# A change to a kernel

A Trainium2 kernel in raw Bass. Each change is traced through the code before it is run; then its result is given, and at the end why.

## The inputs

From the reference program:

~~~python
kernel_name = 'mk_gps_d2_gnn_r32_e562d3'
~~~

The reference program's inputs, by name, type and shape:

~~~text
x: float32 [625, 256]
src: int32 [20000]
dst: int32 [20000]
L0_gnn_W_l: float32 [256, 256]
L0_gnn_W_r: float32 [256, 256]
L0_gnn_att: float32 [4, 64]
L0_gnn_bias: float32 [256]
L0_gnn_gamma: float32 [256]
L0_gnn_beta: float32 [256]
L0_mix_ln1_g: float32 [256]
L0_mix_ln1_b: float32 [256]
L0_mix_Wx: float32 [256, 256]
L0_mix_bx: float32 [256]
L0_mix_Wq: float32 [32, 4]
L0_mix_Wk: float32 [32, 4]
L0_mix_Wv: float32 [32, 32]
L0_mix_Wo: float32 [256, 256]
L0_mix_bo: float32 [256]
L0_mix_ln2_g: float32 [256]
L0_mix_ln2_b: float32 [256]
L0_mix_W1: float32 [256, 1024]
L0_mix_b1: float32 [1024]
L0_mix_W2: float32 [1024, 256]
L0_mix_b2: float32 [256]
L0_ffn_gate_w: float32 [256, 16]
L0_ffn_gate_b: float32 [16]
L0_ffn_w1: float32 [16, 256, 512]
L0_ffn_w2: float32 [16, 256, 512]
L0_ffn_w3: float32 [16, 512, 256]
L1_gnn_Wq: float32 [256, 256]
L1_gnn_bq: float32 [256]
L1_gnn_Wk: float32 [256, 256]
L1_gnn_bk: float32 [256]
L1_gnn_Wv: float32 [256, 256]
L1_gnn_bv: float32 [256]
L1_gnn_Wskip: float32 [256, 256]
L1_gnn_bskip: float32 [256]
L1_gnn_Wgate: float32 [1, 768]
L1_gnn_bgate: float32 [1]
L1_gnn_ln_w: float32 [256]
L1_gnn_ln_b: float32 [256]
L1_gnn_prelu_a: float32 []
L1_mix_kln_weight: float32 [8, 1, 32]
L1_mix_kln_bias: float32 [8, 1, 32]
L1_mix_vln_weight: float32 [8, 1, 32]
L1_mix_vln_bias: float32 [8, 1, 32]
L1_ffn_ln1_w: float32 [256]
L1_ffn_ln2_w: float32 [256]
L1_ffn_wq: float32 [256, 256]
L1_ffn_wk: float32 [128, 256]
L1_ffn_wv: float32 [128, 256]
L1_ffn_wo: float32 [256, 256]
L1_ffn_router_w: float32 [8, 256]
L1_ffn_w1: float32 [8, 682, 256]
L1_ffn_w2: float32 [8, 256, 682]
L1_ffn_w3: float32 [8, 682, 256]
~~~

## The kernel

This version passes the check below. Parts that the changes do not touch are left out, as marked.

~~~python
from contextlib import ExitStack
import numpy as np
import concourse.bass as bass
from concourse import mybir
ALU = mybir.AluOpType
ACT = mybir.ActivationFunctionType
AX = mybir.AxisListType
F32 = mybir.dt.float32
BF16 = mybir.dt.bfloat16
FP16 = mybir.dt.float16
I32 = mybir.dt.int32
U32 = mybir.dt.uint32
N, D, E = 625, 256, 20000
P, T = 125, 5
K2 = D // 128
CHUNKS = [(0, 375, (0, 1, 2)), (375, 250, (3, 4))]
H = 4
HD = D // H
# ... lines 19 to 21 left out
NBLK = 8
DH = D // NBLK
# ... lines 24 to 29 left out
BANKS = 8
VW = 96
# ... lines 32 to 54 left out
SLOTS = 128
# ... lines 56 to 74 left out
class Chain:
    def __init__(self, eng, sem, base=0):
        self.eng, self.sem, self.base, self.n = eng, sem, base, 0
    def note(self, ins):
        self.n += 1
        return ins.then_inc(self.sem, 1)
    def fence(self):
        self.eng.wait_ge(self.sem, self.base + self.n)
    def link(self, ins):
        self.note(ins)
        self.fence()
ARENA = 18436
def build(nc, x_in, src_in, dst_in, vec0_in, vec1_in, fb_in, w0_in, w1_in, w2_in, mixw_in, exp0_in, exp0o_in,
          exp1_in, exp1o_in, exp1r_in, rope_in, out):
    ctx = ExitStack()
    with ctx:
        sems = {}
        def sem(name):
            if name not in sems:
                sems[name] = ctx.enter_context(nc.semaphore(name))
            return sems[name]
# ... lines 96 to 102 left out
        vec = sb("vec", [P, V_SIZE])
# ... lines 104 to 114 left out
        x, xn, ta, tb, tc, td, te = (sb(n, [P, T, D]) for n in ("x", "xn", "ta", "tb", "tc", "td", "te"))
        xlr = sb("xlr", [P, T, 2 * D])
        fa, fb_, fc, fd = (sb(n, [128, K2, N]) for n in ("fa", "fb", "fc", "fd"))
        kvbd = sb("kvbd", [NBLK * KR, D])
        ckv = sb("ckv", [128, K2, 128])
        stats, mv, rstd = sb("stats", [P, T, 6]), sb("mv", [P, T, 2]), sb("rstd", [P, T])
        hstat = sb("hstat", [P, 4, T * NBLK])
# ... lines 122 to 136 left out
        before = sb("before", [P, P], BF16)
# ... lines 138 to 144 left out
        gpart, gate = sb("gpart", [P, 3, T]), sb("gate", [P, T])
# ... lines 146 to 153 left out
        nmask = sb("nmask", [P, T, N], BF16)
# ... lines 155 to 192 left out
        banks = [ctx.enter_context(nc.psum_tensor(f"bank{b}", [128, 512], F32)) for b in range(BANKS)]
        full = [sem(f"full{b}") for b in range(BANKS)]
        free = [sem(f"free{b}") for b in range(BANKS)]
# ... lines 196 to 198 left out
        ticket = {}
        def V(layer, name):
            i = VECS[layer].index(name) * D
            return vec[:, i:i + D].unsqueeze(1).to_broadcast([P, T, D])
        def Vt(layer, name, width=D):
            i = VECS[layer].index(name) * D
            return vec[:, i:i + width]
# ... lines 206 to 208 left out
        def got(eng, name):
            b, n, _ = ticket[name if isinstance(name, tuple) else (name,)]
            eng.wait_ge(full[b], n)
            return banks[b], free[b]
        def read_out(eng, *key):
            last = {}
            for name, (b, _, n) in ticket.items():
                if name[:len(key)] == key:
                    last[b] = max(last.get(b, 0), n)
            assert last, key
            for b, n in last.items():
                eng.wait_ge(free[b], n)
# ... lines 221 to 224 left out
        all_tiles = lambda m: T
# ... lines 226 to 242 left out
        def _(pe):
            def group(name):
                b = ring["at"] % ring["n"]
                ring["at"] += 1
                return bank_for(name, b)
            def bank_for(name, b):
                if uses[b]:
                    pe.wait_ge(free[b], uses[b])
# ... lines 251 to 254 left out
            def all_free():
                for b in range(BANKS):
                    pe.wait_ge(free[b], uses[b])
            def to_fm(name, src):
                for k in range(K2):
                    for c, (off, w, tiles) in enumerate(CHUNKS):
                        bank, done = group((name, k, c))
                        for t in tiles:
                            mm = pe.transpose(bank[:, t * P - off:t * P - off + P],
                                              src[:, t, k * 128:(k + 1) * 128], ident[0:P, 0:P])
                        mm.then_inc(done, 1)
            def linear_tm(name, f, rhs, width, ks=K2):
                for t in range(T):
                    bank, done = group((name, t))
                    for k in range(ks):
                        mm = pe.matmul(bank[0:P, 0:width], f[:, k, t * P:(t + 1) * P], rhs(k),
                                       start=(k == 0), stop=(k == ks - 1))
                    mm.then_inc(done, 1)
            def linear_fm(name, f, weights, m_tiles, ks=K2):
                for m in range(m_tiles):
                    for c, (off, w, _) in enumerate(CHUNKS):
                        bank, done = group((name, m, c))
                        for k in range(ks):
                            mm = pe.matmul(bank[:, 0:w], W(weights, k)[:, m * 128:(m + 1) * 128],
                                           f[:, k, off:off + w], start=(k == 0), stop=(k == ks - 1))
                        mm.then_inc(done, 1)
# ... lines 281 to 293 left out
            for t in range(T):
                bank, done = group(("qv", t))
                for k in range(K2):
                    mm = pe.matmul(bank[0:P, k * 144:k * 144 + 144], fc[:, k, t * P:(t + 1) * P],
                                   mixw[:, :, :].rearrange("p a b -> p (a b)"), start=True, stop=True)
                mm.then_inc(done, 1)
            for c, (off, w, _) in enumerate(CHUNKS):
                bank, done = group(("kT", c))
                for k in range(K2):
                    mm = pe.matmul(bank[0:32, 0:w], mixk[:, k, :], fc[:, k, off:off + w],
                                   start=(k == 0), stop=(k == 1))
                mm.then_inc(done, 1)
            pe.wait_ge(sem("ksoft"), 1)
            bank, done = group("kN")
            for t in range(T):
                mm = pe.transpose(bank[0:P, t * 32:t * 32 + 32], fd[0:32, 0, t * P:(t + 1) * P], ident[0:32, 0:32])
            mm.then_inc(done, 1)
            pe.wait_ge(sem("qsoft"), 1)
            for c, (off, w, tiles) in enumerate(CHUNKS):
                bank, done = group(("qT", c))
                for t in tiles:
                    mm = pe.transpose(bank[0:32, t * P - off:t * P - off + P], te[:, t, 0:32], ident[0:P, 0:P])
                mm.then_inc(done, 1)
            read_out(pe, "kN")
            read_out(pe, "qv")
            bank, done = group("kv")
            for t in range(T):
                mm = pe.matmul(bank[0:32, 0:D], te[:, t, 32:64], td[:, t, :], start=(t == 0), stop=(t == T - 1))
            mm.then_inc(done, 1)
            read_out(pe, "kv")
            read_out(pe, "qT")
            for m in range(K2):
                for c, (off, w, _) in enumerate(CHUNKS):
                    bank, done = group(("qkv", m, c))
                    pe.matmul(bank[:, 0:w], kvbd[:, m * 128:(m + 1) * 128], fd[0:32, 1, off:off + w],
                              start=True, stop=True).then_inc(done, 1)
# ... lines 330 to 350 left out
            with pe.Fori(0, NG // 4) as i:
                for b in range(4):
                    s = b % 2
                    pe.wait_ge(sem("onehot"), i * 4 + (b + 1))
                    for j in range(G):
                        for m in range(T):
# ... lines 357 to 360 left out
                            mm = pe.matmul(rest, lhsT, oh[:, s, 0, j, 512:N], start=False, stop=False,
                                           skip_group_check=True)
                    mm.then_inc(sem("onehot_used"), 1)
            zeros(False).then_inc(sem("counted"), 1)
            pe.wait_ge(sem("counts_out"), 1)
            def attend(name, scores, v_rows, tiles_of):
                ring["n"] = 6
                def turn(i):
                    pe.wait_ge(sem(name + "_prob"), i + 1)
                    for c, off, w, tiles in chunks_upto(tiles_of(steps[i][0])):
                        bank, done = group((name, "pT", i, c))
                        for t in tiles:
                            mm = pe.transpose(bank[0:P, t * P - off:t * P - off + P],
                                              prob[:, i % 3, t * P:(t + 1) * P], ident[0:P, 0:P])
                        mm.then_inc(done, 1)
                def sum_v(i):
                    m, h = steps[i]
                    b = 6 + m % 2
                    if h == 0 and uses[b]:
                        pe.wait_ge(free[b], uses[b])
                    read_out(pe, name, "pT", i)
                    for t in range(tiles_of(m)):
                        mm = pe.matmul(banks[b][0:P, h * 128:h * 128 + VW], probT[:, i % 3, t * P:(t + 1) * P],
                                       v_rows(t, h), start=(t == 0), stop=(t == tiles_of(m) - 1))
                    mm.then_inc(sem(name + "_sum"), 1)
                    if h == H - 1:
                        uses[b] += 1
                        ticket[(name, "agg", m)] = (b, 0, uses[b])
                if scores:
                    scores(0, *steps[0])
                for i in range(len(steps) + 3):
                    if i + 1 < len(steps) and scores:
                        scores(i + 1, *steps[i + 1])
                    if 2 <= i < len(steps) + 2:
                        turn(i - 2)
                    if i >= 3:
                        sum_v(i - 3)
                ring["n"] = BANKS
            attend("l0", None, lambda t, h: xlr[:, t, h * HD:h * HD + VW], all_tiles)
            def experts(name, nblk, units, w_in, w_out, n_out):
                nu = len(units)
                def row_nodes(b, s):
                    pe.wait_ge(sem(name + "_sel"), b + 1)
                    after(pe, sem(name + "_ids"), b)
                    for q in range(2 * T):
                        mm = pe.matmul(banks[7][:, 0:2], sel[:, s, q, :], node_id[:, q % T, :], start=(q == 0),
                                       stop=(q == 2 * T - 1))
                    mm.then_inc(sem(name + "_nodes"), 1)
                def turn_rows(b, s):
                    pe.wait_ge(sem(f"{name}_xs{s}"), (b - s) * 8 + 16)
                    after(pe, sem(name + "_xsT"), b)
                    for k in range(K2):
                        mm = pe.transpose(banks[0][:, k * 128:(k + 1) * 128], xs[:, s, k * 128:(k + 1) * 128],
                                          ident[:, :])
                    mm.then_inc(sem(name + "_turned"), 1)
                def hidden(b, s):
                    pe.wait_ge(sem(f"{name}_in{s}"), (b - s) * 8 + 16)
                    pe.wait_ge(sem(name + "_xsT"), b + 1)
                    for j, tiles in enumerate(units):
                        buf = j if nu == 2 else s
                        after(pe, sem(name + "_mul"), b * nu + (j - 1))
                        for q in range(2):
                            for i, (m, rows) in enumerate(tiles):
                                for k in range(K2):
                                    mm = pe.matmul(banks[1 + 2 * q + buf][0:rows, i * SLOTS:(i + 1) * SLOTS],
                                                   w_in(s, q, k, m, rows), xsT[:, s, k, :],
                                                   start=(k == 0), stop=(k == 1))
                        mm.then_inc(sem(name + "_hid"), 1)
                def output(b, s):
# ... lines 430 to 433 left out
                    for m, rows in flat:
                        mm = pe.matmul(banks[5 + s][:, 0:D], hid[0:rows, s, m, :], w_out(s, m), start=(m == 0),
                                       stop=(m == len(flat) - 1))
                    mm.then_inc(sem(name + "_out"), 1)
# ... lines 438 to 451 left out
            def ranks(name, ne):
                pe.wait_ge(sem(name + "_picked"), 1)
                for what, m in (("rank", before), ("total", ones16)):
                    bank, done = group((name, what))
                    pe.matmul(bank[0:P, 0:T * NE0], m[:, :], pick16[:, :, :].rearrange("p t e -> p (t e)"),
                              start=True, stop=True).then_inc(done, 1)
            pe.wait_ge(sem("xn1"), T)
            to_fm("xnT1", xn)
            read_out(pe, "xnT1")
            linear_tm("gate0", fa, lambda k: W("gate0", k), NE0)
            ranks("e0", NE0)
            experts("e0", NBLK0, UNITS0,
                    lambda s, q, k, m, rows: exw[:, s, (q * 2 + k) * HID0 + m * HT0:(q * 2 + k) * HID0 + m * HT0 + rows],
                    lambda s, m: exo[:, s, m * D:(m + 1) * D], 1)
            pe.wait_ge(sem("xn2"), T)
            to_fm("xnT2", xn)
            read_out(pe, "xnT2")
            pe.wait_ge(sem("w1_in"), 16)
# ... lines 470 to 489 stand in the diff
            def l1_scores(i, m, h):
                k = h // 2
                for c, (off, w, _) in enumerate(CHUNKS):
                    bank, done = group(("l1", "s", i, c))
                    pe.matmul(bank[0:P, 0:w], fc[:, k, m * P:(m + 1) * P], fq[:, k, h % 2, off:off + w],
# ... lines 495 to 500 stand in the diff
            for name in ("aq", "aqr", "ak", "akr"):
                linear_fm(name, fa, name, K2)
            linear_tm("av", fa, lambda k: W("av", k), 128)
            pe.wait_ge(sem("roped"), 12)
            read_out(pe, "av")
            def l2_scores(i, m, h):
                g = h // 2
                for c, off, w, _ in chunks_upto(m + 1):
                    bank, done = group(("l2", "s", i, c))
                    pe.matmul(bank[0:P, 0:w], fq[:, g, h % 2, m * P:(m + 1) * P], fc[:, g, off:off + w],
                              start=True, stop=True).then_inc(done, 1)
            attend("l2", l2_scores, lambda t, h: td[:, t, (h // 2) * HD:(h // 2) * HD + VW], causal_tiles)
            read_out(pe, "l2", "agg")
            to_fm("yT", te)
            read_out(pe, "yT")
            linear_tm("ao", fa, lambda k: W("ao", k), D)
            pe.wait_ge(sem("flat"), 1)
            to_fm("flatT", ta)
            read_out(pe, "flatT")
            linear_tm("gate1", fa, lambda k: W("gate1", k), NE1)
# ... lines 521 to 525 left out
        def _(dve):
            own = Chain(dve, sem("dve_own"))
            v = nc.vector
            def inverse_root(dst, src, times, plus):
                n = dst.shape[1]
                val, bits, sq = root[:, 0, 0:n], root[:, 1, 0:n], root[:, 2, 0:n]
                own.link(v.tensor_scalar(val, src, times, plus, ALU.mult, ALU.add))
                own.link(v.tensor_scalar(bits.bitcast(I32), val.bitcast(I32), 1, None, ALU.logical_shift_right))
                own.link(v.tensor_scalar(dst.bitcast(I32), bits.bitcast(I32), -1.0, float(0x5F3759DF), ALU.mult,
                                         ALU.add))
                for _ in range(3):
                    own.link(v.tensor_tensor(sq, dst, dst, ALU.mult))
                    own.link(v.scalar_tensor_tensor(sq, sq, -0.5, val, ALU.mult, ALU.mult))
                    own.link(v.scalar_tensor_tensor(dst, sq, 1.5, dst, ALU.add, ALU.mult))
            def layernorm(src, dst, eps, done, stats_of=range(T)):
                for t in stats_of:
                    own.note(v.bn_stats(stats[:, t, :], src[:, t, :]))
                own.fence()
                for t in range(T):
                    own.note(v.bn_aggr(mv[:, t, :], stats[:, t, :]))
                own.fence()
                inverse_root(rstd[:, :], mv[:, :, 1], 1.0, eps)
                for t in range(T):
                    v.tensor_scalar(dst[:, t, :], src[:, t, :], mv[:, t, 0:1], rstd[:, t:t + 1], ALU.subtract,
                                    ALU.mult).then_inc(done[0], 1)
                dve.wait_ge(done[0], done[1])
            def affine(dst, layer, g, b, done):
                own.link(v.tensor_tensor(dst[:, :, :], dst[:, :, :], V(layer, g), ALU.mult))
                v.tensor_tensor(dst[:, :, :], dst[:, :, :], V(layer, b), ALU.add).then_inc(done, 1)
            def rmsnorm(src, dst, weight, junk, done):
                for t in range(T):
                    own.note(v.tensor_tensor_reduce(junk[:, t, :], src[:, t, :], src[:, t, :], 1.0 / D, 0.0, ALU.mult,
                                                    ALU.add, rsum[:, t:t + 1]))
                own.fence()
                inverse_root(rstd[:, :], rsum[:, :], 1.0, 1e-6)
                for t in range(T):
                    ins = v.scalar_tensor_tensor(dst[:, t, :], src[:, t, :], rstd[:, t:t + 1], Vt(1, weight), ALU.mult,
                                                 ALU.mult)
                ins.then_inc(done, 1)
            def from_fm(name, dst):
                for c, (off, w, _) in enumerate(CHUNKS):
                    bank, freed = got(dve, (name, 1, c))
                    v.tensor_copy(dst[:, 1, off:off + w], bank[:, 0:w]).then_inc(freed, 1)
# ... lines 569 to 572 left out
            def score_group(g, b, ch):
# ... lines 574 to 583 left out
                v.tensor_reduce(sc_ring[:, s, :, :].rearrange("p g h -> p (g h)"),
                                zl.rearrange("p (a c) -> p a c", c=HD), AX.X, ALU.add).then_inc(sem("scored"), 1)
# ... lines 586 to 604 left out
            layernorm(x, xn, 1e-5, (sem("xn0"), T))
# ... lines 606 to 614 left out
            for t in range(T):
                bank, freed = got(dve, ("lr", t))
                v.tensor_copy(xlr[:, t, :], bank[0:P, :]).then_inc(freed, 1)
            layernorm(xn, ta, 1e-5, (sem("ln1"), T))
            dve.wait_ge(sem("vec0_in"), 16)
            affine(ta, 0, "ln1_g", "ln1_b", sem("mixh"))
# ... lines 621 to 639 left out
            v.tensor_scalar(kstat[:, 1:2], kstat[:, 0:1], -1.0, None, ALU.mult).then_inc(sem("kmax"), 1)
            own.fence()
            q4 = te[:, :, 0:32].rearrange("p t (h r) -> p t h r", h=NBLK)
            qst = hstat[:, 0, :].rearrange("p (t h) -> p t h", t=T)
            qsu = hstat[:, 1, :].rearrange("p (t h) -> p t h", t=T)
            def spread(a):
                return a.unsqueeze(3).to_broadcast([P, T, NBLK, KR])
            own.link(v.tensor_reduce(qst, q4, AX.X, ALU.max))
            v.tensor_tensor(q4, q4, spread(qst), ALU.subtract).then_inc(sem("qshift"), 1)
            dve.wait_ge(sem("kexp"), 1)
            own.link(v.reciprocal(kstat[:, 0:1], kstat[:, 2:3]))
            v.tensor_scalar(fd[0:32, 0, :], fd[0:32, 0, :], kstat[:, 0:1], None, ALU.mult).then_inc(sem("ksoft"), 1)
            dve.wait_ge(sem("qexp"), 1)
            own.link(v.tensor_reduce(qst, q4, AX.X, ALU.add))
            own.link(v.reciprocal(qsu, qst))
            v.tensor_tensor(q4, q4, spread(qsu), ALU.mult).then_inc(sem("qsoft"), 1)
            score_early(1)
            bank, freed = got(dve, "kN")
            v.tensor_copy(te[:, :, 32:64], bank[0:P, 0:160].rearrange("p (t r) -> p t r", t=T))\
                .then_inc(freed, 1)
            for c, (off, w, _) in enumerate(CHUNKS):
                bank, freed = got(dve, ("qT", c))
                v.tensor_copy(fd[0:32, 1, off:off + w], bank[0:32, 0:w]).then_inc(freed, 1)
            bank, freed = got(dve, "kv")
            dve.wait_ge(sem("blocks"), 1)
            v.tensor_tensor(kvbd[:, :], bank[0:32, 0:D], block4[:, :], ALU.mult)\
                .then_inc(freed, 1)
            for c, (off, w, _) in enumerate(CHUNKS):
                bank, freed = got(dve, ("qkv", 1, c))
                v.tensor_copy(fb_[:, 1, off:off + w], bank[:, 0:w]).then_inc(freed, 1)
            for t in range(T):
                bank, freed = got(dve, ("attn", t))
                v.tensor_tensor(tb[:, t, :], bank[0:P, 0:D], tb[:, t, :], ALU.add).then_inc(freed, 1)
            read_out(dve, "attn")
            score_early(2)
            layernorm(tb, ta, 1e-5, (sem("ln2"), T))
            affine(ta, 0, "ln2_g", "ln2_b", sem("h2"))
            own.link(v.tensor_tensor(tb[:, :, :], tb[:, :, :], V(0, "b2"), ALU.add))
            from_fm("h2T", fb_)
            score_early(3, 4)
            for t in range(T):
                bank, freed = got(dve, ("m2", t))
                v.tensor_tensor(tb[:, t, :], bank[0:P, 0:D], tb[:, t, :], ALU.add).then_inc(freed, 1)
            read_out(dve, "m2")
# ... lines 684 to 688 left out
                        onehots(o + (b * per + c), c % 2)
            dve.wait_ge(sem("iotas"), 4)
            scores_and_onehots(EARLY, 4, 0, 2, early)
            with dve.Fori(0, PACED) as i:
                scores_and_onehots(i * 4 + (EARLY + 4), 4, i * 8 + 8, 2,
                                   Chain(dve, sem("edge_own"), i * (4 * EDGE_LINKS) + (EARLY + 4) * EDGE_LINKS))
            for z in range(EARLY + 4 + 4 * PACED, NG):
                score_group(z, z, Chain(dve, sem("edge_own"), z * EDGE_LINKS))
            REST = N - 512
            dve.wait_ge(sem("counted"), 1)
            dve.wait_ge(sem("zeros_out"), T * 16)
            for m in range(T):
                own.note(v.tensor_copy(cnt[:, m, 0:512], banks[m][0:P, :]))
            own.note(v.tensor_copy(cnt[:, 0:4, 512:N], banks[5][0:P, 0:4 * REST].rearrange("p (m n) -> p m n", m=4)))
            v.tensor_copy(cnt[:, 4, 512:N], banks[6][0:P, 0:REST]).then_inc(sem("counts_out"), 1)
# ... lines 704 to 710 stand in the diff
                        dve.wait_ge(sem(name + "_prob"), i - 2)
                    take_scores(i, m, h)
                    v.tensor_scalar(rneg[:, i:i + 1], rmx[:, i:i + 1], -1.0, None, ALU.mult)\
                        .then_inc(sem(name + "_max"), 1)
                def weights(i):
                    if not weigh:
                        return
                    m, h = steps[i]
                    dve.wait_ge(sem(name + "_exp"), i + 1)
                    if i >= 3:
                        read_out(dve, name, "pT", i - 3)
                    v.tensor_tensor_reduce(prob[:, i % 3, :], expd[:, i % 3, :], cnt[:, m, :], 1.0, 0.0, ALU.mult,
                                           ALU.add, rden[:, i:i + 1]).then_inc(sem(name + "_prob"), 1)
                def normalize(m):
                    cols = slice(m * H, (m + 1) * H)
                    dve.wait_ge(sem(name + "_prob"), (m + 1) * H)
                    own.link(guard(rrec[:, cols], rden[:, cols]))
                    own.link(v.reciprocal(rrec[:, cols], rrec[:, cols]))
                    dve.wait_ge(sem(name + "_sum"), (m + 1) * H)
                    b = 6 + m % 2
                    v.tensor_tensor(dst[:, m, :].rearrange("p (h c) -> p h c", h=H),
# ... lines 732 to 737 stand in the diff
                        maxima(i)
                    if i >= 2:
# ... lines 740 to 745 stand in the diff
                dve.wait_ge(sem(f"sdense{m % 2}"), 16 * (m // 2 + 1))
                v.tensor_tensor_reduce(masked[:, i % 3, :], sdense[:, m % 2, :, h], nmask[:, m, :], 1.0, -3e38,
                                       ALU.add, ALU.max, rmx[:, i:i + 1]).then_inc(sem("l0_taken"), 1)
                dve.wait_ge(sem("l0_taken"), i + 1)
            def from_banks(name, mask, scale, tiles_of):
                def take(i, m, h):
                    parts = chunks_upto(tiles_of(m))
                    for c, off, w, _ in parts:
                        bank, freed = got(dve, (name, "s", i, c))
                        v.tensor_tensor_reduce(
                            masked[:, i % 3, off:off + w], bank[0:P, 0:w], mask(m, off, w), scale, -3e38,
                            ALU.add, ALU.max, (rmx if c == 0 else rmx_a)[:, i:i + 1]).then_inc(freed, 1)
                    read_out(dve, name, "s", i)
                    if len(parts) == 2:
                        own.link(v.tensor_tensor(rmx[:, i:i + 1], rmx[:, i:i + 1], rmx_a[:, i:i + 1], ALU.max))
                return take
            attend("l0", l0_take, all_tiles, True,
                   lambda o, a: v.tensor_scalar(o, a, 1e-16, None, ALU.add), te)
            own.link(v.tensor_tensor(te[:, :, :], te[:, :, :], V(0, "g_bias"), ALU.add))
            v.tensor_scalar(tc[:, :, :], te[:, :, :], 0.0, None, ALU.min).then_inc(sem("elu_min"), 1)
            dve.wait_ge(sem("elu_exp"), 1)
            own.link(v.scalar_tensor_tensor(te[:, :, :], te[:, :, :], 0.0, tc[:, :, :], ALU.max, ALU.add))
            own.link(v.scalar_tensor_tensor(te[:, :, :], te[:, :, :], -1.0, xn[:, :, :], ALU.add, ALU.add))
            layernorm(te, ta, 1e-5, (sem("ln_g0"), T))
            affine(ta, 0, "g_gamma", "g_beta", sem("g0"))
            dve.wait_ge(sem("g0"), 1)
            own.link(v.tensor_tensor(x[:, :, :], x[:, :, :], ta[:, :, :], ALU.add))
            own.link(v.tensor_tensor(x[:, :, :], x[:, :, :], tb[:, :, :], ALU.add))
            def route(name, gate_name, ne, nblk, bias, eps):
                for t in range(T):
                    bank, freed = got(dve, (gate_name, t))
                    if bias is None:
                        ins = v.tensor_copy(lg[:, t, 0:ne], bank[0:P, 0:ne])
                    else:
                        ins = v.tensor_tensor(lg[:, t, 0:ne], bank[0:P, 0:ne], bias, ALU.add)
                    ins.then_inc(freed, 1)
                read_out(dve, gate_name)
                wide = lambda a: a[:, :].unsqueeze(2).to_broadcast([P, T, ne])
                own.link(v.tensor_reduce(rmax[:, :], lg[:, :, 0:ne], AX.X, ALU.max))
                v.tensor_tensor(lg[:, :, 0:ne], lg[:, :, 0:ne], wide(rmax), ALU.subtract)\
                    .then_inc(sem(gate_name + "_sh"), 1)
                dve.wait_ge(sem(gate_name + "_exp"), 1)
                own.link(v.tensor_reduce(rsum[:, :], pr[:, :, 0:ne], AX.X, ALU.add))
                own.link(v.reciprocal(rinv[:, :], rsum[:, :]))
                own.link(v.tensor_tensor(pr[:, :, 0:ne], pr[:, :, 0:ne], wide(rinv), ALU.mult))
                for t in range(T):
                    own.note(v.max(top8[:, t, :], pr[:, t, 0:ne]))
                own.fence()
                for t in range(T):
                    own.note(v.max_index(topi[:, t, :], top8[:, t, :], pr[:, t, 0:ne]))
                own.fence()
                own.link(v.tensor_copy(topf[:, :, :], topi[:, :, :]))
                for t in range(T):
                    for j in range(2):
                        own.note(v.tensor_scalar(pick[:, j, t, :], iota_e[:, :], topf[:, t, j:j + 1], None,
                                                 ALU.is_equal))
                own.fence()
# ... lines 803 to 832 left out
                own.link(v.tensor_tensor(rank[:, :, :], rank[:, :, :],
                                         first[:, :].unsqueeze(1).to_broadcast([P, T, NE0]), ALU.add))
                for j in range(2):
                    own.link(v.tensor_tensor(pick[:, j, :, :], pick[:, j, :, :], rank[:, :, :], ALU.mult))
                    own.link(v.tensor_reduce(slotf[:, j, :], pick[:, j, :, :], AX.X, ALU.add))
                own.note(v.tensor_copy(slot_rel[:, :], slotf[:, :, :].rearrange("p j t -> p (j t)")))
                v.tensor_copy(sloti[:, :, :], slotf[:, :, :]).then_inc(sem(name + "_slots"), 1)
                own.fence()
            def experts(name, nblk, units, then):
                nu = len(units)
                def select(b, s):
                    after(dve, sem(name + "_nodes"), b - 1)
                    after(dve, sem(name + "_shift"), b)
                    v.tensor_tensor(sel[:, s, :, :], iota_s[:, :].unsqueeze(1).to_broadcast([P, 2 * T, SLOTS]),
                                    slot_rel[:, :].unsqueeze(2).to_broadcast([P, 2 * T, SLOTS]), ALU.is_equal)\
                        .then_inc(sem(name + "_sel"), 1)
                    dve.wait_ge(sem(name + "_sel"), b + 1)
                    v.tensor_scalar(slot_rel[:, :], slot_rel[:, :], float(SLOTS), None, ALU.subtract)\
# ... lines 851 to 855 left out
                def step(b, s):
# ... lines 857 to 861 left out
                    for j, tiles in enumerate(units):
                        buf = j if nu == 2 else s
                        dve.wait_ge(sem(name + "_silu"), b * nu + (j + 1))
                        for i0, m0, n, rows in runs(tiles):
                            ins = v.tensor_tensor(hid[0:rows, s, m0:m0 + n, :],
                                                  banks[3 + buf][0:rows, i0 * SLOTS:(i0 + n) * SLOTS]
                                                  .rearrange("p (m n) -> p m n", n=SLOTS),
                                                  silu[0:rows, buf, i0:i0 + n, :], ALU.mult)
# ... lines 870 to 879 left out
                node_ids(0, 0)
                node_ids(1, 1)
                select(2, 0)
                block_steps(dve, nblk, step)
                copy_y(nblk - 1, (nblk - 1) % 2)
                for t in range(T):
                    dve.wait_ge(sem(f"{name}_back{t}"), 2 * 16)
                    for j in range(2):
                        v.scalar_tensor_tensor(x[:, t, :], yg[:, j, t, :], wtop[:, t, j:j + 1], x[:, t, :],
                                               ALU.mult, ALU.add).then_inc(sem(name + "_added"), 1)
                        dve.wait_ge(sem(name + "_added"), 2 * t + j + 1)
                    if then is not None:
                        then(t)
            layernorm(x, xn, 1e-5, (sem("xn1"), T))
            from_fm("xnT1", fa)
# ... lines 895 to 917 stand in the diff
                for rows, to in halves(1, off, w):
                    ins = v.tensor_scalar(to, bank[rows, 0:w], fbias[rows, FB_BQ + 1:FB_BQ + 2], None, ALU.add)
                ins.then_inc(freed, 1)
            for c, (off, w, _) in enumerate(CHUNKS):
# ... lines 922 to 948 stand in the diff
                                                ALU.add))
# ... lines 950 to 961 stand in the diff
            dve.wait_ge(sem("rope_in"), 16)
            for name, f in (("aq", fb_), ("ak", fc)):
                for m in range(K2):
                    for c, (off, w, _) in enumerate(CHUNKS):
                        bank, freed = got(dve, (name, m, c))
                        v.tensor_tensor(f[:, m, off:off + w], bank[:, 0:w], rope[:, 0, off:off + w],
                                        ALU.mult).then_inc(freed, 1)
                read_out(dve, name)
                for m in range(K2):
                    for c, (off, w, _) in enumerate(CHUNKS):
                        bank, freed = got(dve, (name + "r", m, c))
                        v.tensor_tensor(fd[:, m, off:off + w], bank[:, 0:w], rope[:, 1, off:off + w],
                                        ALU.mult).then_inc(freed, 1)
                        read_out(dve, name + "r", m, c)
                        for rows, to in (halves(m, off, w) if name == "aq" else [(slice(0, 128), f[:, m, off:off + w])]):
                            v.tensor_tensor(to, f[rows, m, off:off + w], fd[rows, m, off:off + w], ALU.add)\
                                .then_inc(sem("roped"), 1)
            for t in range(T):
                bank, freed = got(dve, ("av", t))
                v.tensor_copy(td[:, t, 0:128], bank[0:P, 0:128]).then_inc(freed, 1)
            attend("l2", from_banks("l2", lambda m, off, w: lower[:, (T - 1 - m) * P + off:(T - 1 - m) * P + off + w],
                                    HD ** -0.5, causal_tiles),
                   causal_tiles, False, lambda o, a: v.tensor_copy(o, a), te)
            from_fm("yT", fa)
            for t in range(T):
                bank, freed = got(dve, ("ao", t))
                v.tensor_tensor(tb[:, t, :], bank[0:P, 0:D], xn[:, t, :], ALU.add).then_inc(freed, 1)
            read_out(dve, "ao")
            rmsnorm(tb, ta, "rms2", td, sem("flat"))
            own.link(v.tensor_tensor(x[:, :, :], x[:, :, :], tb[:, :, :], ALU.add))
            from_fm("flatT", fa)
# ... lines 993 to 995 left out
        def _(act):
            a = nc.scalar
            def from_fm(name, dst):
                for c, (off, w, _) in enumerate(CHUNKS):
                    bank, freed = got(act, (name, 0, c))
                    a.activation(dst[:, 0, off:off + w], bank[:, 0:w], ACT.Copy).then_inc(freed, 1)
            def biased(name, f, bias, func=ACT.Identity, tiles=(0,)):
                for m in tiles:
                    for c, (off, w, _) in enumerate(CHUNKS):
                        bank, freed = got(act, (name, m, c))
                        a.activation(f[:, m, off:off + w], bank[:, 0:w], func, bias=fbias[:, bias + m:bias + m + 1])\
                            .then_inc(freed, 1)
            from_fm("xnT0", fa)
# ... lines 1009 to 1015 left out
            a.activation(te[:, :, 0:32], te[:, :, 0:32], ACT.Exp).then_inc(sem("qexp"), 1)
            for c, (off, w, _) in enumerate(CHUNKS):
                bank, freed = got(act, ("qkv", 0, c))
# ... lines 1019 to 1021 left out
            def attend(name, tiles_of, weigh):
                def exponentials(i):
                    w = tiles_of(steps[i][0]) * P
                    act.wait_ge(sem(name + "_max"), i + 1)
                    if weigh:
                        if i >= 3:
                            act.wait_ge(sem(name + "_prob"), i - 2)
                        a.activation(expd[:, i % 3, 0:w], masked[:, i % 3, 0:w], ACT.Exp, bias=rneg[:, i:i + 1])\
                            .then_inc(sem(name + "_exp"), 1)
                    else:
                        if i >= 3:
                            read_out(act, name, "pT", i - 3)
                        a.activation(prob[:, i % 3, 0:w], masked[:, i % 3, 0:w], ACT.Exp, bias=rneg[:, i:i + 1],
                                     accum_out=rden[:, i:i + 1]).then_inc(sem(name + "_prob"), 1)
                def turned_out(i):
                    if i >= 3:
                        act.wait_ge(sem(name + "_sum"), i - 2)
                    for c, off, w, _ in chunks_upto(tiles_of(steps[i][0])):
                        bank, freed = got(act, (name, "pT", i, c))
                        a.activation(probT[:, i % 3, off:off + w], bank[0:P, 0:w], ACT.Copy).then_inc(freed, 1)
                for i in range(len(steps) + 2):
                    if i < len(steps):
                        exponentials(i)
                    if i >= 2:
                        turned_out(i - 2)
# ... lines 1047 to 1092 left out
            attend("l1", all_tiles, True)
            act.wait_ge(sem("glogit"), 1)
# ... lines 1095 to 1103 left out
        def _(pool):
# ... lines 1105 to 1198 left out
            for q in range(2):
                p.memset(fq[(1 - q) * HD:(2 - q) * HD, :, q, :], 0.0).then_inc(sem("fq_zeros"), 1)
            choices("e1", row_tab[1], NBLK1)
        @block.sync
        def _(sp):
# ... lines 1204 to 1212 left out
            for q in range(4):
                rows = slice(32 * q, 32 * q + 32)
                sp.dma_start(mixw[rows, q, :], mixw_in[:, 0:KR + DH]).then_inc(sem("mixw_in"), 16)
                for k in range(K2):
                    at = (4 * k + q) * KR
                    sp.dma_start(mixk[rows, k, at:at + KR], mixw_in[:, KR + DH:]).then_inc(sem("mixw_in"), 16)
# ... lines 1219 to 1233 left out
            for m in range(T):
                if m >= 2:
                    sp.wait_ge(sem("l0_taken"), (m - 1) * H)
# ... lines 1237 to 1264 left out
            sp.dma_start(vec[:, 0:V_SIZE], vec1_in.partition_broadcast(P)).then_inc(sem("vec1_in"), 16)
# ... lines 1266 to 1275 left out
def kernel(**inputs):
# ... lines 1277 to 1287 left out
    l1 = [a["L1_gnn_bv"], a["L1_gnn_bskip"], a["L1_gnn_Wgate"], a["L1_gnn_ln_w"], a["L1_gnn_ln_b"],
# ... lines 1289 to 1338 left out
~~~

## The check

Each version is built for the chip and then run in the instruction-level simulator with its race detector on. The run must end, and the outputs must be finite and agree with the reference within bounds. A version can fail by a data race, a semaphore race, a deadlock, NaN or inf, wrong values, a read of memory that it has not written, or a refusal by the build. The simulator fills memory that was never written with NaN and refuses most reads of bytes that still belong to an earlier tile.

## Change 1, to the kernel above

~~~diff
--- before.py
+++ after.py
@@ -470,20 +470,6 @@
             linear_fm("gq", fa, "gq", K2)
             linear_fm("gk", fa, "gk", K2)
             linear_tm("gvs", fa, lambda k: W("gvs", k), 2 * D)
-            pe.wait_ge(sem("cmix"), 1)
-            for k in range(K2):
-                bank, done = group(("ckv", k))
-                for t in range(T):
-                    mm = pe.matmul(bank[:, 0:128], ta[:, t, k * 128:(k + 1) * 128], tb[:, t, k * 128:(k + 1) * 128],
-                                   start=(t == 0), stop=(t == T - 1))
-                mm.then_inc(done, 1)
-            read_out(pe, "ckv")
-            for t in range(T):
-                bank, done = group(("cout", t))
-                for k in range(K2):
-                    mm = pe.matmul(bank[0:P, k * 128:(k + 1) * 128], fa[:, k, t * P:(t + 1) * P], ckv[:, k, :],
-                                   start=True, stop=True)
-                mm.then_inc(done, 1)
             read_out(pe, "gq")
             read_out(pe, "gk")
             read_out(pe, "gvs")
@@ -495,6 +481,20 @@
                               start=True, stop=True).then_inc(done, 1)
             pe.wait_ge(sem("fq_zeros"), 2)
             attend("l1", l1_scores, lambda t, h: xlr[:, t, h * HD:h * HD + VW], all_tiles)
+            pe.wait_ge(sem("cmix"), 1)
+            for k in range(K2):
+                bank, done = group(("ckv", k))
+                for t in range(T):
+                    mm = pe.matmul(bank[:, 0:128], td[:, t, k * 128:(k + 1) * 128], tc[:, t, k * 128:(k + 1) * 128],
+                                   start=(t == 0), stop=(t == T - 1))
+                mm.then_inc(done, 1)
+            read_out(pe, "ckv")
+            for t in range(T):
+                bank, done = group(("cout", t))
+                for k in range(K2):
+                    mm = pe.matmul(bank[0:P, k * 128:(k + 1) * 128], fa[:, k, t * P:(t + 1) * P], ckv[:, k, :],
+                                   start=True, stop=True)
+                mm.then_inc(done, 1)
             pe.wait_ge(sem("ah"), 1)
             to_fm("ahT", ta)
             read_out(pe, "ahT")
@@ -704,7 +704,7 @@
             own.fence()
             dve.wait_ge(sem("counts_out"), 1)
             own.link(v.tensor_scalar(nmask[:, :, :], cnt[:, :, :], 0.0, -BIG, ALU.is_equal, ALU.mult))
-            def attend(name, take_scores, tiles_of, weigh, guard, dst):
+            def attend(name, take_scores, tiles_of, weigh, guard, dst, beside=None):
                 def maxima(i):
                     m, h = steps[i]
                     if not weigh and i >= 3:
@@ -732,6 +732,8 @@
                                     banks[b][0:P, :].rearrange("p (h c) -> p h c", h=H)[:, :, 0:HD],
                                     rrec[:, cols].unsqueeze(2).to_broadcast([P, H, HD]), ALU.mult)\
                         .then_inc(free[b], 1)
+                    if beside is not None:
+                        dve.wait_ge(free[b], ticket[(name, "agg", m)][2])
                 n = len(steps)
                 for i in range(n + 2):
                     if i < n:
@@ -740,6 +742,8 @@
                         weights(i - 2)
                     if i >= 7 and (i - 7) % H == 0:
                         normalize((i - 7) // H)
+                    if beside is not None:
+                        beside(i)
                 normalize(T - 1)
                 read_out(dve, name, "agg")
             def l0_take(i, m, h):
@@ -895,23 +899,6 @@
             route("e0", "gate0", NE0, NBLK0, vec[:, V_GATEB:V_GATEB + NE0], 0.0)
             experts("e0", NBLK0, UNITS0, lambda t: own.note(v.bn_stats(stats[:, t, :], x[:, t, :])))
             layernorm(x, xn, 1e-5, (sem("xn2"), T), stats_of=())
-            heads = lambda a: a[:, :, :].rearrange("p t (h c) -> p (t h) c", h=NBLK)
-            hb = lambda r: hstat[:, r, :].unsqueeze(2).to_broadcast([P, T * NBLK, DH])
-            own.link(v.tensor_reduce(hstat[:, 0, :], heads(xn), AX.X, ALU.add))
-            own.link(v.tensor_scalar(hstat[:, 0, :], hstat[:, 0, :], 1.0 / DH, None, ALU.mult))
-            own.link(v.tensor_tensor(heads(ta), heads(xn), hb(0), ALU.subtract))
-            own.link(v.tensor_tensor(tb[:, :, :], ta[:, :, :], ta[:, :, :], ALU.mult))
-            own.link(v.tensor_reduce(hstat[:, 1, :], heads(tb), AX.X, ALU.add))
-            inverse_root(hstat[:, 2, :], hstat[:, 1, :], 1.0 / (DH - 1), 0.0)
-            own.link(v.scalar_tensor_tensor(hstat[:, 1, :], hstat[:, 1, :], 1.0 / (DH - 1), hstat[:, 2, :], ALU.mult,
-                                            ALU.mult))
-            own.link(v.tensor_scalar(hstat[:, 1, :], hstat[:, 1, :], 1e-5, None, ALU.add))
-            own.link(v.reciprocal(hstat[:, 2, :], hstat[:, 1, :]))
-            own.link(v.tensor_tensor(heads(ta), heads(ta), hb(2), ALU.mult))
-            dve.wait_ge(sem("vec1_in"), 16)
-            own.link(v.tensor_tensor(tb[:, :, :], ta[:, :, :], V(1, "vln_w"), ALU.mult))
-            own.link(v.tensor_tensor(tb[:, :, :], tb[:, :, :], V(1, "vln_b"), ALU.add))
-            affine(ta, 1, "kln_w", "kln_b", sem("cmix"))
             from_fm("xnT2", fa)
             for c, (off, w, _) in enumerate(CHUNKS):
                 bank, freed = got(dve, ("gq", 1, c))
@@ -922,27 +909,60 @@
                 bank, freed = got(dve, ("gk", 1, c))
                 v.tensor_scalar(fc[:, 1, off:off + w], bank[:, 0:w], fbias[:, FB_BK + 1:FB_BK + 2], None, ALU.add)\
                     .then_inc(freed, 1)
+            dve.wait_ge(sem("vec1_in"), 16)
             for t in range(T):
                 bank, freed = got(dve, ("gvs", t))
                 v.tensor_tensor(xlr[:, t, :], bank[0:P, :], Vt(1, "bv", 2 * D), ALU.add)\
                     .then_inc(freed, 1)
+            heads = lambda a: a[:, :, :].rearrange("p t (h c) -> p (t h) c", h=NBLK)
+            hb = lambda r: hstat[:, r, :].unsqueeze(2).to_broadcast([P, T * NBLK, DH])
+            def gate_parts(t):
+                skip = xlr[:, t, D:2 * D]
+                own.link(v.tensor_tensor(ta[:, t, :], skip, te[:, t, :], ALU.subtract))
+                for j, (a, w) in enumerate(((skip, "wg_skip"), (te[:, t, :], "wg_rst"), (ta[:, t, :], "wg_diff"))):
+                    own.note(v.tensor_tensor_reduce(tb[:, t, :], a, Vt(1, w), 1.0, 0.0, ALU.mult, ALU.add,
+                                                    gpart[:, j, t:t + 1]))
+                    own.fence()
+            def beside_l1(i):
+                if i == 0:
+                    own.link(v.tensor_reduce(hstat[:, 0, :], heads(xn), AX.X, ALU.add))
+                elif i == 1:
+                    own.link(v.tensor_scalar(hstat[:, 0, :], hstat[:, 0, :], 1.0 / DH, None, ALU.mult))
+                    own.link(v.tensor_tensor(heads(td), heads(xn), hb(0), ALU.subtract))
+                elif i == 2:
+                    own.link(v.tensor_tensor(tc[:, :, :], td[:, :, :], td[:, :, :], ALU.mult))
+                elif i == 3:
+                    own.link(v.tensor_reduce(hstat[:, 1, :], heads(tc), AX.X, ALU.add))
+                elif i == 4:
+                    inverse_root(hstat[:, 2, :], hstat[:, 1, :], 1.0 / (DH - 1), 0.0)
+                elif i == 5:
+                    own.link(v.scalar_tensor_tensor(hstat[:, 1, :], hstat[:, 1, :], 1.0 / (DH - 1), hstat[:, 2, :],
+                                                    ALU.mult, ALU.mult))
+                    own.link(v.tensor_scalar(hstat[:, 1, :], hstat[:, 1, :], 1e-5, None, ALU.add))
+                    own.link(v.reciprocal(hstat[:, 2, :], hstat[:, 1, :]))
+                elif i == 6:
+                    own.link(v.tensor_tensor(heads(td), heads(td), hb(2), ALU.mult))
+                elif i == 8:
+                    own.link(v.tensor_tensor(tc[:, :, :], td[:, :, :], V(1, "vln_w"), ALU.mult))
+                elif i == 10:
+                    own.link(v.tensor_tensor(tc[:, :, :], tc[:, :, :], V(1, "vln_b"), ALU.add))
+                elif i == 12:
+                    own.link(v.tensor_tensor(td[:, :, :], td[:, :, :], V(1, "kln_w"), ALU.mult))
+                elif i == 14:
+                    v.tensor_tensor(td[:, :, :], td[:, :, :], V(1, "kln_b"), ALU.add).then_inc(sem("cmix"), 1)
+                elif i == 16:
+                    own.link(v.tensor_tensor(x[:, :, :], x[:, :, :], xn[:, :, :], ALU.add))
+                elif i >= 9 and (i - 9) % H == 0:
+                    gate_parts((i - 9) // H)
+            attend("l1", from_banks("l1", lambda m, off, w: nmask[:, m, off:off + w], HD ** -0.5, all_tiles),
+                   all_tiles, True, lambda o, a: v.tensor_scalar(o, a, 1e-30, None, ALU.max), te, beside_l1)
+            gate_parts(T - 1)
+            own.link(v.tensor_tensor(gate[:, :], gpart[:, 0, :], gpart[:, 1, :], ALU.add))
+            v.tensor_tensor(gate[:, :], gate[:, :], gpart[:, 2, :], ALU.add).then_inc(sem("glogit"), 1)
             for k in range(K2):
                 bank, freed = got(dve, ("ckv", k))
                 v.scalar_tensor_tensor(ckv[:, k, :], bank[:, 0:128], 1.0 / N, block32[:, :], ALU.mult, ALU.mult)\
                     .then_inc(freed, 1)
-            for t in range(T):
-                bank, freed = got(dve, ("cout", t))
-                v.tensor_tensor(tc[:, t, :], bank[0:P, 0:D], xn[:, t, :], ALU.add).then_inc(freed, 1)
-            attend("l1", from_banks("l1", lambda m, off, w: nmask[:, m, off:off + w], HD ** -0.5, all_tiles),
-                   all_tiles, True, lambda o, a: v.tensor_scalar(o, a, 1e-30, None, ALU.max), te)
-            own.link(v.tensor_tensor(ta[:, :, :], xlr[:, :, D:2 * D], te[:, :, :], ALU.subtract))
-            for j, (a, w) in enumerate(((xlr[:, :, D:2 * D], "wg_skip"), (te, "wg_rst"), (ta, "wg_diff"))):
-                for t in range(T):
-                    own.note(v.tensor_tensor_reduce(tb[:, t, :], a[:, t, :], Vt(1, w), 1.0, 0.0, ALU.mult, ALU.add,
-                                                    gpart[:, j, t:t + 1]))
-                own.fence()
-            own.link(v.tensor_tensor(gate[:, :], gpart[:, 0, :], gpart[:, 1, :], ALU.add))
-            v.tensor_tensor(gate[:, :], gate[:, :], gpart[:, 2, :], ALU.add).then_inc(sem("glogit"), 1)
             dve.wait_ge(sem("gated"), 1)
             for t in range(T):
                 own.note(v.scalar_tensor_tensor(te[:, t, :], ta[:, t, :], gate[:, t:t + 1], te[:, t, :], ALU.mult,
@@ -950,12 +970,14 @@
             own.fence()
             layernorm(te, ta, 1e-5, (sem("ln_g1"), T))
             affine(ta, 1, "ln_w", "ln_b", sem("g1"))
+            for t in range(T):
+                bank, freed = got(dve, ("cout", t))
+                v.tensor_tensor(x[:, t, :], bank[0:P, 0:D], x[:, t, :], ALU.add).then_inc(freed, 1)
             dve.wait_ge(sem("g1"), 1)
             own.link(v.tensor_scalar(te[:, :, :], ta[:, :, :], 0.0, vec[:, V_PRELU:V_PRELU + 1], ALU.min, ALU.mult))
             own.link(v.scalar_tensor_tensor(ta[:, :, :], ta[:, :, :], 0.0, te[:, :, :], ALU.max, ALU.add))
+            read_out(dve, "cout")
             own.link(v.tensor_tensor(x[:, :, :], x[:, :, :], ta[:, :, :], ALU.add))
-            read_out(dve, "cout")
-            own.link(v.tensor_tensor(x[:, :, :], x[:, :, :], tc[:, :, :], ALU.add))
             layernorm(x, xn, 1e-5, (sem("xn3"), T))
             rmsnorm(xn, ta, "rms1", tb, sem("ah"))
             from_fm("ahT", fa)
~~~

### Trace

1. Hunks in order.
 - PE: the `ckv`/`cout` groups move from before `attend("l1")` to after it; the operands become `td` and `tc` instead of `ta` and `tb`.
 - DVE `attend`: new parameter `beside`, a wait on `free[b]` after `normalize`, and a call `beside(i)` per trip.
 - DVE: the head-norm block is removed, `vec1_in` is waited for before `gvs`, and `gate_parts` and `beside_l1` are added (`ta`, `tb`, `tc`, `td`, `te`, `hstat`, `gpart`, `x`).
 - The `ckv` drain comes after `glogit`.
 - `cout` is added directly into `x`, and `read_out(dve, "cout")` moves up one line.

2. Does the arithmetic survive? Previously `tc = cout + xn` and `x = x + ta + tc`. Now trip 16 does `x += xn`, then `cout` is added to `x` tile by tile, then `ta`. The sum is the same apart from rounding order. For the keys and values, the old `ta` (kln) was lhsT and the old `tb` (vln) was rhs. The new matmul has `td` as lhsT, and `td` gets `kln_w`/`kln_b`; `tc` is rhs and gets `vln_w`/`vln_b`. The roles match.

3. Trips of `beside_l1`. There are T*H = 20 steps, so `range(n + 2)` is 0..21.
 - Trip 0: head sums into `hstat` row 0.
 - Trip 1: mean, then `td = xn - mean`.
 - Trip 2: `tc = td*td`.
 - Trip 3: sum into row 1.
 - Trips 4 and 5: root and reciprocal into row 2.
 - Trip 6: `td *= row 2`.
 - Trip 8: `tc = td * vln_w`; trip 10 adds `vln_b`.
 - Trips 12 and 14: `td` gets the key affine.
 - Trip 16: `x += xn`.

 The `elif i >= 9 and (i - 9) % H == 0` branch takes 9, 13, 17 and 21, all odd, so no even branch shadows it. That gives `gate_parts` 0, 1, 2, 3, and `gate_parts(T - 1)` after the loop covers 4. Trip 12 overwrites `td` only after trip 8 has read it.

4. Is each same-engine read after write fenced? The Trainium skill's Vector page warns that the DRAIN does not make such a read safe. Every step is an `own.link`, which increments and waits, except trip 14. Trip 14 increments `cmix`, and DVE does not read `td` again. In `gate_parts`, the `ta` write is linked, and each reduction into `tb[:, t, :]` is followed by `own.fence()`, so rewriting the junk buffer is ordered too. This closes.

5. Does `gate_parts(t)` read a finished `te[:, t, :]`? `normalize(m)` runs at i = 7, 11, 15, 19 for m = 0..3, each two trips before its gate part. Its last write increments `free[b]`, and the new line `dve.wait_ge(free[b], ticket[(name, "agg", m)][2])` waits for precisely that count. For m = 0, b = 6; for m = 1, b = 7; for m = 2, bank 6 again, one use higher. `normalize(4)` precedes `read_out(dve, name, "agg")`, which precedes `gate_parts(4)`. Could a different increment meet the wait? PE refills bank 6 only after `pe.wait_ge(free[b], uses[b])`, so earlier uses have already been counted. The ticket exists because the PE body, which fills `ticket`, stands before the DVE body that looks names up with `got`.

6. Does PE see complete `td` and `tc`? PE runs `pe.wait_ge(sem("cmix"), 1)` before the `ckv` matmuls. The only visible increment is trip 14's `td` write; `tc` was finished and waited for at trip 10. One wait thus covers both operands, provided no omitted line increments `cmix`.

7. Is there a cycle? PE reaches the `cmix` wait after its last `sum_v`, while DVE increments it at trip 14 without needing anything after `attend`. The `ckv` groups need free banks. With `ring["n"]` back at 8 they may land on 6 or 7, whose `uses` were advanced by `sum_v`; `bank_for` waits for `normalize`, which DVE runs before draining `ckv`. DVE next increments `glogit`, drains `ckv` for k = 0 and 1, then waits for `gated`, which the ACT side presumably gives after `act.wait_ge(sem("glogit"), 1)`; those ACT lines are left out. PE's `read_out(pe, "ckv")` is met by the two drains. Five `cout` groups then fill banks before DVE reaches them; eight banks hold five groups, and PE's next need is `ah`, which DVE sends after `cout`. No loop appears.

8. Who still holds `td` and `tc` when DVE first writes them? The visible `td` reader is the PE `kv` matmul, whose result DVE took with `got(dve, "kv")` long before. `tc` was the ELU buffer, closed by `elu_exp`. Could `td` share bytes with an attention buffer? It is made by `sb` in the same expression as `tc`, which was already live across `attend("l1")`; no overlay of it shows in the printed lines. Later, l2 reads `td[:, t, 64:160]` although `av` fills only 0:128. Columns 128:160 hold finite leftovers, and `normalize` keeps only `0:HD` of each head's bank columns. The `av` copies come after PE finished `ckv`.

9. Are other late reads safe? `cout` reads `fa` (xnT2) later than before. The next `fa` writers are the `ahT` copies, which wait for PE groups issued after `cout`, and the skill states that matmuls complete in program order. `xn` is read at trips 0, 1 and 16, all before `layernorm(x, xn, ...)`. `xlr` skip columns are read by DVE while PE reads them as value padding, so that is read against read. `ta` and `tb` are no longer PE operands at this stage, so the `gate_parts` writes meet no PE reader.

10. Was a wait lost with the removed block? `vec1_in` was waited for there; it now stands before `Vt(1, "bv", 2 * D)`, the first layer-1 vector read left on DVE. `gq`/`gk` use `fbias`, not `vec`. `heads` and `hb` are redefined before use. `inverse_root` with n = 40 uses the same scratch, and DVE is its only visible user.

11. Does `x` race with itself at the end? Trip 16 is linked. The `cout` adds touch separate tiles, each incrementing `free`, and `read_out(dve, "cout")` now precedes `x += ta`, so all five have landed. Operands are SBUF except one PSUM input each, which VectorE allows, and all start at partition 0.

12. The riskiest new access is the read of `te[:, t, :]` in the middle of attention, closed by the `free[b]` wait; next is the `td`/`tc` handover, closed by `cmix`. What remains is omitted code that might touch `td`. A pass is forecast.

Verdict before the run: it passes the check (chance of passing: 89 in 100).

### Result

The version passed the check.

## Why change 1 passed

A near version failed with a data race:

~~~text
RaceCondition: Single-core race (core 0)
READ(vec) without proper synchronization with prior op WRITE(vec) that updates vec1_in to 16, but this READ only waited on vec1_in >= 0. The prior op is SDMA packets on HWDGE queue of SP (qSPDynamicHW) engines 0,1,2,3,4 (#84 on engine 0).
Prior Instruction I-7631 :  SP DMACopy out=[dt.float32@vec_set:[[3330, 125], [1, 3330]]] in=[dt.float32@in_vec1_set:[[0, 125], [1, 3330]]] queue=qSPDynamicHW mode=Copy oob_is_err=True cce_op=AluOpType.bypass single_packet=False ant_dge_precooked=True  update:S[vec1_in]+=16
[cut]
~~~

From that version to this one:

~~~diff
--- before.py
+++ after.py
@@ -910,4 +910,5 @@
                 v.tensor_scalar(fc[:, 1, off:off + w], bank[:, 0:w], fbias[:, FB_BK + 1:FB_BK + 2], None, ALU.add)\
                     .then_inc(freed, 1)
+            dve.wait_ge(sem("vec1_in"), 16)
             for t in range(T):
                 bank, freed = got(dve, ("gvs", t))
@@ -954,5 +955,4 @@
                 elif i >= 9 and (i - 9) % H == 0:
                     gate_parts((i - 9) // H)
-            dve.wait_ge(sem("vec1_in"), 16)
             attend("l1", from_banks("l1", lambda m, off, w: nmask[:, m, off:off + w], HD ** -0.5, all_tiles),
                    all_tiles, True, lambda o, a: v.tensor_scalar(o, a, 1e-30, None, ALU.max), te, beside_l1)
~~~

The likeliest place to break was the `vec` operand. SP loads the layer-1 vectors with `sp.dma_start(vec[:, 0:V_SIZE], vec1_in.partition_broadcast(P)).then_inc(sem("vec1_in"), 16)`. In the kernel before the change, DVE's `dve.wait_ge(sem("vec1_in"), 16)` stood inside the head-norm block, which ran before the `gvs` loop, so it also covered `Vt(1, "bv", 2 * D)` there. Change 1 removes that block and moves its layer-1 reads into `beside_l1`, but puts the wait directly before the `gvs` loop.

The near version put the same wait after the loop, just before `attend("l1", ...)`. Its message reports READ(vec) against the SP DMA I-7631, with the reader having "only waited on vec1_in >= 0". The text is cut before naming the reader; it is likely the first `gvs` add, the layer-1 `vec` read that the two versions guard differently. Moving that one line is the whole difference, and the version passed.

The rule is the Trainium skill's DMA page: the data has landed once the full increment has arrived, here 16. The other new accesses are ordered mainly by DVE's `own.link` and `own.fence`, by the `free[b]` wait after `normalize`, by `cmix`, and by `read_out(dve, "cout")`.

The trace in hindsight. Step 10 decided it: it asked what wait left with the removed block and found `dve.wait_ge(sem("vec1_in"), 16)` before `Vt(1, "bv", 2 * D)`, the spot where the near version raced. Step 12 ranked the `te` read and the `td`/`tc` handover above it; both were closed by the quoted waits.

Recounted: 20 steps, trips 0 to 21, gate parts at 9, 13, 17 and 21, n = 40, and l2 reading `td` columns 64:160 all hold.

Step 7 guessed that ACT's left-out lines give `gated` after `glogit`, and steps 6 and 8 rested on unseen users of `cmix` and `td`. The pass settles those doubts for the simulator; a chip run is not run.

To carry over. When a block that is moved or deleted contains the only wait for a DMA, find every remaining reader of that DMA's data on the engine and check that the wait stands before the first of them, not just before the moved code.
